# A change to a kernel

A Trainium2 kernel in raw Bass. Each change is traced through the code before it is run; then its result is given, and at the end why.

## The kernel

This version passes the check below. Parts that the changes do not touch are left out, as marked.

~~~python
import math
import concourse.bass as bass
from concourse import mybir
from contextlib import ExitStack
from dataclasses import dataclass
F32 = mybir.dt.float32
BF16 = mybir.dt.bfloat16
F32R = mybir.dt.float32r
I32 = mybir.dt.int32
ALU = mybir.AluOpType
ACT = mybir.ActivationFunctionType
AX = mybir.AxisListType
P = 128
# ... lines 14 to 33 left out
    def tile(self, half):
        return self.m + half * self.par
def step_at(n):
    return Step(n, n // 2, n % 2, (n // 2) % 2)
def graph_layers_kernel(nc, x, adj, ptr, Wq, bq, Wk, bk, Wv, bv, W, out):
    N, D = x.shape
    T = N // P
    HT = T // 2
    KD = D // P
    CH = 512
    BPC = CH // P
    NG = N // CH
    HALF = N // 2
    HC = HALF // CH
    NPTR = ptr.shape[0]
# ... lines 49 to 56 left out
    XW = D + 2
    HALFWAY = HT // 2
# ... lines 59 to 61 left out
    HALF_SCALE = 0.5 / float(D) ** 0.5
# ... lines 63 to 68 left out
    with ctx:
        def sb(name, shape, dt=F32):
            return ctx.enter_context(nc.sbuf_tensor(name, shape, dt))
        def sem(name):
            return ctx.enter_context(nc.semaphore(name))
# ... lines 74 to 77 left out
        w1 = sb("w1", [P, KD, D])
        bqk = sb("bqk", [P, 2, KD])
        junk = sb("junk", [P, 4, D], BF16)
        ident = sb("ident", [P, P])
        ident_b = sb("ident_b", [P, P], BF16)
        ones_b = sb("ones_b", [P, P], BF16)
        graph_col = sb("graph_col", [P, T])
# ... lines 85 to 87 left out
        ptr_f = sb("ptr_f", [P, NPTR])
        in_upper = sb("in_upper", [P, NPTR])
        below_end = sb("below_end", [P, NPTR])
        borders = sb("borders", [P, HT])
        border_hit = sb("border_hit", [P, HT])
        checks = sb("checks", [P, 4])
        fast = sb("fast", [P, 1], I32)
# ... lines 95 to 102 stand in the diff
        neg_top = sb("neg_top", [P, 2, 2])
        esum = sb("esum", [P, 2, 2, 2])
        tot = sb("tot", [P, 2])
# ... lines 106 to 112 left out
        v = [sb(f"v{i}", [P, T]) for i in range(9)]
        rec = sb("rec", [P, T])
        turn = sb("turn", [P, T])
# ... lines 116 to 121 stand in the diff
                             ("adjU", N * 4), ("small", 57 * P * 4)):
            region[name] = at
            at += -(-size_b // 32) * 32
        def place(name, shape, where, offset=0, dt=F32):
            return nc.alloc_sbuf_tensor_at(name, shape, dt, offset=region[where] + offset)
        values = place("values", [P, T, XW], "values")
# ... lines 128 to 134 stand in the diff
        def place_small(name, shape, dt=F32):
            words = 1
            for n in shape[1:]:
                words *= n
            first = next(small)
            for _ in range(-(-words // P) - 1):
                next(small)
            return place(name, shape, "small", first, dt)
        probT = place_small("probT", [P, 2, BPC, P])
        xt = place_small("xt", [P, 2, 2, D])
        x1 = place_small("x1", [P, 2, 2, XW])
        cent = place_small("cent", [P, 2, D])
# ... lines 147 to 153 stand in the diff
        far_part = place_small("far_part", [P, P])
        near_part = place_small("near_part", [P, P])
        q_low = place_small("q_low", [P, KD, P])
        stage_at = next(small)
        q_hi = place("q_hi", [P, KD, P], "small", stage_at, F32R)
        q_lo = place("q_lo", [P, KD, P], "small", stage_at + KD * P * 4, F32R)
        keysU_hi = place("keysU_hi", [P, KD, HALF], "keys", 0, F32R)
        keysU_lo = place("keysU_lo", [P, KD, HALF], "keys", KD * HALF * 4, F32R)
# ... lines 162 to 169 stand in the diff
        mask_c = place("mask_c", [P, CH], "scores")
        factor_c = place("factor_c", [P, CH], "scores", CH * 4)
        near_c = place("near_c", [P, CH], "scores", 2 * CH * 4)
        product = place("product", [P, T, XW], "low")
        X_hi = place("X_hi", [P, T, XW], "qx", 0, F32R)
# ... lines 175 to 185 left out
        qx_v = qx[:, :, :].rearrange("p (g j) c -> p g j c", j=BPC)
# ... lines 187 to 195 left out
        val_v = values[:, :, :].rearrange("p (g j) d -> p g j d", j=BPC)
        graph_t = graph_row[:, :].rearrange("p (t c) -> p t c", c=P)
        adjL_t = adjL[:, :, :].rearrange("p a (t c) -> p a t c", c=P)
        adjL_q = adjL[:, :, :].rearrange("p a (s f) -> p a s f", s=QD)
        first_adj = [adjL_q[:, 0], adj_1[:, :, :], adjL_q[:, 1], adj_3[:, :, :]]
        def psum(name, banks):
# ... lines 202 to 215 stand in the diff
        s_const = sem("vector_constants_ready")
        s_wt_ps = sem("weights_turned")
        s_wt_hi = sem("turned_weights_high_ready")
        s_wt = sem("turned_weights_ready")
        s_diag = sem("diag_ready")
        s_grow_ps = sem("graph_row_in_psum")
        s_grow = sem("graph_row_copied")
        s_fast = sem("path_chosen")
        s_var = sem("variance_ready")
        s_std = sem("deviation_ready")
        s_norm = sem("normalised")
        s_hT_ps = sem("h_turned")
        s_hT_hi = sem("hT_high_ready")
# ... lines 229 to 235 stand in the diff
        s_beside = sem("adj_upper_rest_in")
        s_adjL = [sem("adj_lower_in0"), sem("adj_lower_in1")]
        s_xt = [sem("x_pair_in0"), sem("x_pair_in1")]
# ... lines 239 to 241 left out
        s_qk_used = sem("scores_read")
        s_seen = sem("waits_carried_for_reduces")
        s_sync_seen = sem("waits_carried_for_addresses")
        s_maxU = sem("upper_maximum_ready")
        s_maxL = sem("lower_maximum_ready")
        s_expB = sem("upper_rest_exp_done")
        s_expU = sem("upper_exp_done")
# ... lines 249 to 268 left out
        g_qk_used = sem("general_scores_read")
# ... lines 270 to 296 left out
        def wait(eng, s, value):
            if not isinstance(value, int) or value > 0:
                eng.wait_ge(s, value)
# ... lines 300 to 326 left out
            return 16 * (s.n // 2 + 1) if isinstance(s.n, int) else s.n * 8 - 8 * s.par + 16
        block = ctx.enter_context(nc.Block())
        @block.sync
# ... lines 330 to 344 stand in the diff
            with sp.Fori(0, (NG - 2) // 2) as i:
                x_group(2 * i + 2, 0)
                x_group(2 * i + 3, 1)
            def x_pair(s):
                wait(sp, s_x1, 2 * s.n - 2)
                sp.dma_start(xt[:, s.par], x_halves[s.tile(HALFWAY)]).then_inc(s_xt[s.par], 16)
            def x1_store(s):
                sp.wait_ge(s_csq, s.n + 1)
                sp.dma_start(x1_halves[s.tile(HALFWAY)], x1[:, s.par]).then_inc(s_x1_out[s.par], 16)
# ... lines 354 to 362 left out
            def mean_adj(t, to, arrived):
                for a in (0, 2, 1, 3):
                    sp.dma_start(to[a * RB:(a + 1) * RB], adj_q[t, a]).then_inc(arrived, 16)
            sp.wait_ge(s_fast, 1)
            flag = sp.value_load(fast[0:1, 0:1], min_val=0, max_val=1)
            with sp.If(flag > 0):
                sp.dma_start(adjU[:, HALF:N], adj_t[HT][:, HALF:N]).then_inc(s_window, 16)
                sp.dma_start(adjU[:, 0:HALF], adj_t[HT][:, 0:HALF]).then_inc(s_beside, 16)
                sp.dma_start(adjL[:, 0], adj_t[0]).then_inc(s_adjL[0], 16)
                sp.wait_ge(s_v_ps, 2 * NG)
                def step(s):
                    nxt = s.plus(1)
                    if is_step(s, HT - 1):
# ... lines 376 to 379 left out
                        sp.wait_ge(s_qk_used, (HC + 1) * (HT - 1) + HC)
                        mean_adj(1, first_adj[1], d_adj_1)
                    else:
                        wait(sp, s_expL, s.n)
                        sp.dma_start(adjL[:, nxt.par], adj_t[nxt.tile(HALFWAY)]).then_inc(s_adjL[nxt.par], 16)
                        sp.wait_ge(s_qk_used, (HC + 1) * s.n + HC)
# ... lines 386 to 404 left out
            with sp.Else():
                sp.wait_ge(s_v_ps, 2 * NG)
                def pair(s):
                    x_pair(s)
                    for slot in range(2):
                        wait(sp, s_pT_ps, (2 * s.n + slot) * NG)
                        sp.dma_start(adjL[:, 0], adj_t[s.tile(HALFWAY) + HT * slot]).then_inc(g_adj, 16)
# ... lines 412 to 433 left out
            for g in range(NG):
                if g * BPC < FIRST_BATCH:
                    sp.wait_ge(s_out_first, g + 1)
                else:
                    sp.wait_ge(s_out, g + 1 - FIRST_BATCH // BPC)
                sp.dma_start(out_g[g], res[:, g * BPC:(g + 1) * BPC, 0:D]).then_inc(s_stored, 16)
            sp.wait_ge(s_stored, 16 * NG)
        @block.gpsimd
        def _(pool):
            pool.iota(row_no_i[:, :], pattern=[[P, T]], base=0, channel_multiplier=1).then_inc(s_rows, 1)
            pool.memset(ident[:, :], 0.0).then_inc(s_ident, 1)
            pool.memset(ones_b[:, :], 1.0).then_inc(s_ident, 1)
            pool.wait_ge(s_ident, 2)
            pool.affine_select(out=ident[:, :], in_=ident[:, :], compare_op=ALU.not_equal, fill=1.0, base=0,
                               pattern=[[-1, P]], channel_multiplier=1).then_inc(s_ident, 1)
            pool.memset(rec[:, :], 1.0)
            pool.memset(turn[:, :], 0.0)
# ... lines 451 to 457 stand in the diff
                always(pool)
                pool.tensor_copy(q_hi[:, :, :].rearrange("p k c -> p (k c)"), qx[:, t, 0:D])
                pool.drain()
                pool.tensor_tensor(q_lo[:, :, :].rearrange("p k c -> p (k c)"), qx[:, t, 0:D],
                                   q_hi[:, :, :].rearrange("p k c -> p (k c)").bitcast(F32), ALU.subtract)\
# ... lines 463 to 466 left out
            def points_whole(pieces):
                pool.wait_ge(s_scale, 1)
                for m, u in pieces:
# ... lines 470 to 475 left out
                    pool.tensor_tensor(X_lo[:, t, 0:D], product[:, t, 0:D], X_hi[:, t, 0:D].bitcast(F32),
                                       ALU.subtract).then_inc(s_early, 1)
# ... lines 478 to 486 left out
            with pool.If(flag > 0):
                def stage_pair(s):
                    wait(pool, s_qk, (HC + 1) * s.n)
                    stage(s.tile(HALFWAY) + HT)
                    stage_low(s.tile(HALFWAY))
                def mask_lower(s):
# ... lines 493 to 495 left out
                    pool.tensor_scalar(same[:, s.par, :], graph_t[:, low, :], graph_col[:, bass.ds(low, 1)], None,
                                       ALU.is_equal).then_inc(s_same, 1)
                    pool.drain()
                    wait(pool, s_maxL, s.n)
# ... lines 500 to 519 left out
                    if is_step(s, HT - 1):
                        points_whole(EARLY_PIECES[-4:])
# ... lines 522 to 528 stand in the diff
                def pair(s):
                    for slot in range(2):
                        wait(pool, g_qk, NG * (2 * s.n + slot))
                        stage(s.tile(HALFWAY) + HT * slot)
                        stage_low(s.tile(HALFWAY) + HT * slot)
                steps(pool, pair)
                points_whole(EARLY_PIECES)
                mean_part()
# ... lines 537 to 557 stand in the diff
                                            ident[:, :])
                last.then_inc(s_hT_ps, 1)
            def three(dst, a, b, a_cols, b_cols, k_first=True, k_last=True):
                for n, (i, j) in enumerate(((0, 0), (0, 1), (1, 0))):
# ... lines 562 to 608 stand in the diff
                wait(pe, s_mx, taken)
                for slot in range(2):
                    for k in range(KD):
                        last = pe.transpose(bank[b][:, (slot * KD + k) * P:(slot * KD + k + 1) * P],
                                            cent[:, slot, k * P:(k + 1) * P], ident[:, :])
# ... lines 614 to 623 left out
            def mean_chunk(t, par, q, n):
                if q == 0 and after(t, 3):
                    wait(pe, d_nom, t - 1)
# ... lines 627 to 717 left out
            with pe.Else():
                pe.wait_ge(s_v, 2 * NG)
                def pair(s):
                    for slot in range(2):
                        n = 2 * s.n + slot
                        pe.wait_ge(s_q, 2 * n + 2)
                        for c in range(NG):
                            wait(pe, g_qk_used, NG * n + c - 1)
# ... lines 726 to 736 left out
                        for c in range(NG):
                            wait(pe, s_pT, NG * n + c - 1)
# ... lines 739 to 743 left out
                            if c == 0:
                                wait(pe, s_x1, n - 1)
# ... lines 746 to 759 left out
                mean_part()
        @block.scalar
# ... lines 762 to 806 stand in the diff
                act.wait_ge(s_cT_ps, s.n + 1)
                act.copy(centT[:, s.mp].rearrange("p k u (h a) c -> p h a (k u) c", a=2)[:, :, s.par],
                         bank[b][:, :].rearrange("p (h n c) -> p h n c", h=2, c=RB)).then_inc(s_cT, 1)
            def cent_squares(s):
                act.wait_ge(s_cent, 2 * s.n + 2)
                always(act)
                for slot in range(2):
                    last = act.activation(junk[:, slot], cent[:, slot], ACT.Square,
                                          accum_out=x1[:, s.par, slot, D + 1:D + 2])
                last.then_inc(s_csq, 1)
            def product_out(s, b=7, to=product_slots):
# ... lines 818 to 821 left out
                for slot in range(2):
                    act.activation(junk[:, 2 + slot], bank[b][:, slot * D:(slot + 1) * D], ACT.Square,
                                   accum_out=sq2[:, kept + slot:kept + slot + 1])
                act.copy(to[:, two, s.m, 0:D], bank[b][:, :].rearrange("p (h d) -> p h d", h=2)).then_inc(s_mx, 1)
                act.drain()
                act.copy(msq_slots[:, two, s.m], sq2[:, kept:kept + 2]).then_inc(s_msq, 1)
            done = [0]
            def asked():
                done[0] += 1
                act.wait_ge(s_f, done[0])
# ... lines 832 to 835 left out
            def product_roots(batch):
                c = BATCH_COLS[batch]
                act.wait_ge(s_msq, 2 * BATCH_END[batch])
                act.activation(quarters(roots[:, 2])[c], msq_slots[c], ACT.Sqrt).then_inc(s_fa, 1)
            def points_high(m):
                for u in range(QD):
                    t = u * PAIRS + m
                    act.activation(X_hi[:, t, 0:D], product[:, t, 0:D], ACT.Copy, scale=v[8][:, t:t + 1]).then_inc(s_hi, 1)
            def point_logs(batch):
# ... lines 845 to 847 left out
                act.activation(quarters(v[5][:, :])[c], quarters(v[3][:, :])[c], ACT.Ln, scale=-1.0,
                               bias=ones[:, 0:1]).then_inc(s_fa, 1)
# ... lines 850 to 860 left out
            def mean_part():
# ... lines 862 to 931 left out
                for fn, src, dst in FINISH_FUNCTIONS:
                    function(fn, src, dst, mean_sq, slice(FIRST_BATCH, T))
            with act.If(flag > 0):
                def exp_upper_rest(s):
                    act.wait_ge(s_maxU, s.n + 1)
                    act.activation(adjU[:, 0:HALF], adjU[:, 0:HALF], ACT.Exp, scale=2.0 * FAR,
# ... lines 938 to 944 stand in the diff
                                   bias=neg_top[:, s.par, 0:1], accum_out=esum[:, s.par, 0, 1:2]).then_inc(s_own, 1)
                def exp_lower(s):
                    act.activation(adjL[:, s.par], adjL[:, s.par], ACT.Exp, scale=2.0 * FAR,
                                   bias=neg_top[:, s.par, 0:1], accum_out=esum[:, s.par, 0, 0:1]).then_inc(s_expL, 1)
                def step(s):
                    last_step = is_step(s, HT - 1)
                    for c in range(HC + 1):
# ... lines 952 to 962 left out
                        act.wait_ge(s_pT_ps, (HC + 1) * s.n + c + 1)
                        wait(act, s_pv, (HC + 1) * s.n + c - 1)
# ... lines 965 to 1004 left out
            with act.Else():
                def pair(s):
                    for slot in range(2):
                        n = 2 * s.n + slot
                        act.wait_ge(g_max, n + 1)
                        act.activation(adjL[:, 0, :], adjL[:, 0, :], ACT.Exp, scale=2.0, bias=neg_top[:, s.par, slot:slot + 1],
                                       accum_out=esum[:, s.par, slot, 0:1]).then_inc(g_exp, 1)
                        for c in range(NG):
                            act.wait_ge(s_pT_ps, NG * n + c + 1)
                            wait(act, s_pv, NG * n + c - 1)
# ... lines 1015 to 1023 left out
                act.copy(product[:, :, 0:D], qx[:, :, 0:D]).then_inc(g_moved, 1)
# ... lines 1025 to 1031 left out
                    adj_high(n)
                act.wait_ge(s_norms[1], 16 * QD * (PAIRS - BATCH_END[0]))
                norm_roots(1)
# ... lines 1035 to 1062 stand in the diff
                dve.memset(borders[:, i:i + 1], float((i + 1) * P))
            dve.wait_ge(s_rows, 1)
# ... lines 1065 to 1132 stand in the diff
                wait(dve, s_x1_out[s.par], 16 * s.m)
                dve.scalar_tensor_tensor(out=x1[:, s.par, slot, 0:D], in0=bank[b][:, 0:D], scalar=tot[:, slot:slot + 1],
                                         in1=xt[:, s.par, slot], op0=ALU.mult, op1=ALU.add).then_inc(s_x1, 1)
            def centre(s):
# ... lines 1137 to 1144 left out
                wait(dve, s_cT_ps, s.n)
                wait(dve, s_csq, s.n)
# ... lines 1147 to 1417 left out
            with dve.If(flag > 0):
                def scores_upper(s, between=None):
                    dve.wait_ge(s_window, 16 * s.n + 16)
                    wait(dve, s_pT_ps, (HC + 1) * (s.n - 2) + HC)
                    for c in range(HC):
                        if c >= 2 and between is not None:
                            between(c)
                        dve.wait_ge(s_qk, (HC + 1) * s.n + c + 1)
                        dve.sem_inc(s_seen, 1)
                        dve.tensor_tensor_reduce(out=scores[:, s.par, c * CH:(c + 1) * CH],
                                                 in0=adjU[:, HALF + c * CH:HALF + (c + 1) * CH],
                                                 in1=bank[1 + (s.par * (HC + 1) + c) % 2][:, :], scale=1.0,
                                                 scalar=-3.0e38, op0=ALU.add, op1=ALU.max,
                                                 accum_out=mx[:, c:c + 1]).then_inc(s_qk_used, 1)
                def scores_lower(s):
# ... lines 1433 to 1451 stand in the diff
                    dve.drain()
                    wait(dve, s_pT_ps, (HC + 1) * (s.n - 1))
                    dve.sem_inc(s_seen, 1)
                    dve.tensor_tensor_reduce(out=own[:, s.par, :], in0=far_part[:, :], in1=near_part[:, :], scale=1.0,
                                             scalar=-3.0e38, op0=ALU.add, op1=ALU.max, accum_out=top[:, :])
# ... lines 1457 to 1524 left out
            with dve.Else():
                def pair(s):
                    for slot in range(2):
                        n = 2 * s.n + slot
                        dve.wait_ge(g_adj, 16 * n + 16)
                        for c in range(NG):
                            cols = slice(c * CH, (c + 1) * CH)
                            dve.tensor_scalar(mask_c[:, :], graph_row[:, cols],
                                              graph_col[:, bass.ds(s.tile(HALFWAY) + HT * slot, 1)], None, ALU.is_equal)
# ... lines 1534 to 1540 stand in the diff
                            dve.tensor_tensor_reduce(out=adjL[:, 0, cols], in0=adjL[:, 0, cols], in1=near_c[:, :], scale=1.0,
                                                     scalar=-3.0e38, op0=ALU.add, op1=ALU.max, accum_out=mx[:, c:c + 1])
                            dve.drain()
                        dve.tensor_reduce(top[:, :], mx[:, 0:NG], AX.X, ALU.max)
                        dve.drain()
                        dve.tensor_scalar(neg_top[:, s.par, slot:slot + 1], top[:, :], -2.0, None, ALU.mult).then_inc(g_max, 1)
                        dve.wait_ge(g_exp, n + 1)
                        for c in range(NG):
                            cols = slice(c * CH, (c + 1) * CH)
                            dve.tensor_scalar(mask_c[:, :], graph_row[:, cols],
                                              graph_col[:, bass.ds(s.tile(HALFWAY) + HT * slot, 1)], None, ALU.is_equal)
# ... lines 1552 to 1589 left out
~~~

## The check

Each version is built for the chip and then run in the instruction-level simulator with its race detector on. The run must end, and the outputs must be finite and agree with the reference within bounds. A version can fail by a data race, a semaphore race, a deadlock, NaN or inf, wrong values, a read of memory that it has not written, or a refusal by the build. The simulator fills memory that was never written with NaN and refuses most reads of bytes that still belong to an earlier tile.

## Change 1, to the kernel above

~~~diff
--- before.py
+++ after.py
@@ -95,8 +95,8 @@
         ln_eps = sb("ln_eps", [P, 1])
         ones = sb("ones", [P, 1])
         bnst = sb("bnst", [P, BPC, 6])
-        mv = sb("mv", [P, BPC, 2])
-        rstd = sb("rstd", [P, BPC])
+        mv = sb("mv", [P, 2, BPC, 2])
+        rstd = sb("rstd", [P, 2, BPC])
         mx = sb("mx", [P, 8])
         top = sb("top", [P, 1])
         least = sb("least", [P, 1])
@@ -116,6 +116,8 @@
         sgn = sb("sgn", [P, 2, 2])
         size = sb("size", [P, 2, 2])
         norms_in = sb("norms_in", [P, T, 2])
+        bias_q, row_w = sgn[:, 0, :], size
+        up_bias = mx[:, HC:HC + 2]
         region, at = {}, -(-nc.sbuf_base // 32) * 32
         for name, size_b in (("keys", 2 * KD * HALF * 4), ("low", HT * XW * 4), ("values", T * XW * 4), ("qx", T * XW * 4),
                              ("graph", N * 2), ("adjL", 2 * N * 4), ("scores", 2 * HALF * 4),
@@ -128,7 +130,7 @@
         qx = place("qx", [P, T, XW], "qx")
         graph_row = place("graph_row", [P, N], "graph", dt=BF16)
         xin = place("xin", [P, 2, BPC, D], "adjL", N * 4)
-        w_raw = place("w_raw", [P, 3, KD, D], "scores")
+        w_raw = place("w_raw", [P, 3, KD, D], "keys")
         counts = place("counts", [P, T, NPTR], "adjU")
         border_eq = place("border_eq", [P, HT, NPTR], "adjL")
         small = iter(range(0, 57 * P * 4, P * 4))
@@ -147,7 +149,7 @@
         centT_at = next(small)
         small = iter(range(centT_at + 2 * KD * QD * P * 4, 57 * P * 4, P * 4))
         centT = place("centT", [P, 2, KD, QD, QD, RB], "small", centT_at)
-        bv_row = place("bv_row", [P, 2, D], "small", centT_at)
+        bv_row = place("bv_row", [P, XW], "small", centT_at)
         diag = place("diag", [P, 2, CH], "small", centT_at + 2 * D * 4, BF16)
         own = place_small("own", [P, 2, P])
         same = place_small("same", [P, 2, P])
@@ -162,8 +164,8 @@
         keysL = place("keysL", [P, HT, XW], "low")
         hT_hi = place("hT_hi", [P, 2, KD, CH], "scores", 0, F32R)
         hT_lo = place("hT_lo", [P, 2, KD, CH], "scores", 2 * KD * CH * 4, F32R)
-        wT_hi = place("wT_hi", [P, 3, KD, D], "adjL", N * 4 + 2 * BPC * D * 4, F32R)
-        wT_lo = place("wT_lo", [P, 3, KD, D], "small", 0, F32R)
+        wT_hi = place("wT_hi", [P, 2, KD, XW], "adjL", N * 4 + 2 * BPC * D * 4, F32R)
+        wT_lo = place("wT_lo", [P, 2, KD, XW], "small", 0, F32R)
         adjL = place("adjL", [P, 2, N], "adjL")
         adjU = place("adjU", [P, N], "adjU")
         scores = place("scores", [P, 2, HALF], "scores")
@@ -202,14 +204,24 @@
             return ctx.enter_context(nc.psum_tensor(name, [P, banks * CH], F32))
         bank0, bank12, bank34, bank5, bank67 = (
             psum(name, n) for name, n in (("bank0", 1), ("bank12", 2), ("bank34", 2), ("bank5", 1), ("bank67", 2)))
+        value_banks = [a[:, :].rearrange("p (j c) -> p j c", j=2)[:, :, 0:XW] for a in (bank34, bank67)]
         bank = [bank0[:, :], bank12[:, 0:CH], bank12[:, CH:2 * CH], bank34[:, 0:CH], bank34[:, CH:2 * CH],
                 bank5[:, :], bank67[:, 0:CH], bank67[:, CH:2 * CH]]
         turned = [bank12[:, :], turned_1[:, :], bank34[:, :], turned_3[:, :]]
         mean_bank = [bank[5], bank[0]]
         first_mean_bank = [bank[5], bank[6], bank[7], bank[0]]
         s_ptr = sem("ptr_in")
-        s_w = sem("weights_in")
-        s_small = sem("biases_and_last_weights_in")
+        s_wqk = sem("weights_of_queries_and_keys_in")
+        s_wv = sem("weights_of_values_in")
+        s_bias = sem("biases_of_queries_and_keys_in")
+        s_bv = sem("bias_of_values_in")
+        s_w1 = sem("last_weights_in")
+        s_wide = sem("query_bias_spread")
+        s_fold_ps = sem("folded_weights_in_psum")
+        s_rest_ps = sem("folded_biases_in_psum")
+        s_col = sem("graph_numbers_ready")
+        s_rstd = sem("reciprocal_deviation_ready")
+        s_kl = sem("lower_keys_ready")
         s_xin = [sem("x_group_in0"), sem("x_group_in1")]
         s_ident = sem("ident_ready")
         s_rows = sem("row_numbers_ready")
@@ -229,7 +241,6 @@
         s_hT = sem("hT_ready")
         s_kq_ps = sem("keys_queries_in_psum")
         s_kq = sem("keys_queries_copied")
-        s_key_lo = sem("upper_keys_low_ready")
         s_v_ps = sem("values_in_psum")
         s_v = sem("values_copied")
         s_window = sem("adj_upper_window_in")
@@ -330,15 +341,15 @@
         def _(sp):
             sp.dma_start(ptr_i[:, :], ptr.rearrange("(a k) -> a k", a=1).partition_broadcast(P)).then_inc(s_ptr, 16)
             sp.dma_start(xin[:, 0], x_g[0]).then_inc(s_xin[0], 16)
-            for n, w in enumerate((Wq, Wk, Wv)):
-                sp.dma_start(w_raw[:, n], w.rearrange("(h p) d -> p h d", p=P)).then_inc(s_w, 16)
+            sp.dma_start(w_raw[:, 0], Wq.rearrange("(h p) d -> p h d", p=P)).then_inc(s_wqk, 16)
+            sp.dma_start(w_raw[:, 1], Wk.rearrange("(h p) d -> p h d", p=P)).then_inc(s_wqk, 16)
+            sp.dma_start(w_raw[:, 2], Wv.rearrange("(h p) d -> p h d", p=P)).then_inc(s_wv, 16)
             with nc.allow_non_contiguous_dma(reason="biases, one column each"):
-                sp.dma_start(bqk[:, 0], bq.rearrange("(h p) -> p h", p=P)).then_inc(s_small, 16)
-                sp.dma_start(bqk[:, 1], bk.rearrange("(h p) -> p h", p=P)).then_inc(s_small, 16)
-            for j in range(2):
-                sp.dma_start(bv_row[:, j], bv.rearrange("(a d) -> a d", a=1).partition_broadcast(P)).then_inc(s_small, 16)
-            sp.dma_start(w1[:, :, :], W.rearrange("(k p) d -> p k d", p=P)).then_inc(s_small, 16)
+                sp.dma_start(bqk[:, 0], bq.rearrange("(h p) -> p h", p=P)).then_inc(s_bias, 16)
+                sp.dma_start(bqk[:, 1], bk.rearrange("(h p) -> p h", p=P)).then_inc(s_bias, 16)
+            sp.dma_start(bv_row[:, 0:D], bv.rearrange("(a d) -> a d", a=1).partition_broadcast(P)).then_inc(s_bv, 16)
             sp.dma_start(xin[:, 1], x_g[1]).then_inc(s_xin[1], 16)
+            sp.dma_start(w1[:, :, :], W.rearrange("(k p) d -> p k d", p=P)).then_inc(s_w1, 16)
             def x_group(g, par):
                 sp.wait_ge(s_hT_ps, g - 1)
                 sp.dma_start(xin[:, par], x_g[g]).then_inc(s_xin[par], 16)
@@ -451,7 +462,30 @@
             pool.drain()
             pool.tensor_copy(X_hi[:, :, D + 1], rec[:, :])
             pool.tensor_copy(X_lo[:, :, D + 1], turn[:, :])
-            pool.wait_ge(s_kq, 2 * KD * NG // 2 + KD)
+            def normalise(g):
+                par = g % 2
+                pool.wait_ge(s_rstd, g + 1)
+                for j in range(BPC):
+                    last = pool.tensor_scalar(xin[:, par, j, :], xin[:, par, j, :], mv[:, par, j, 0:1],
+                                              rstd[:, par, j:j + 1], ALU.subtract, ALU.mult)
+                last.then_inc(s_norm, 1)
+            def diagonal(g):
+                pool.wait_ge(s_col, 1)
+                wait(pool, s_grow_ps, g - 1)
+                for j in range(BPC):
+                    t = g * BPC + j
+                    last = pool.tensor_scalar(diag[:, g % 2, j * P:(j + 1) * P], ident_b[:, :],
+                                              graph_col[:, t:t + 1], None, ALU.mult)
+                last.then_inc(s_diag, 1)
+            normalise(0)
+            normalise(1)
+            diagonal(0)
+            for g in range(NG):
+                if g < NG - 2:
+                    normalise(g + 2)
+                if g < NG - 1:
+                    diagonal(g + 1)
+            pool.wait_ge(s_kq, KD * (NG // 2 + 1))
             pool.wait_ge(s_fast, 1)
             flag = pool.value_load(fast[0:1, 0:1], min_val=0, max_val=1)
             def stage(t):
@@ -522,7 +556,7 @@
                 stage_pair(step_at(0))
                 pool.wait_ge(s_grow, NG)
                 mask_lower(step_at(0))
-                pool.wait_ge(s_kq, 2 * KD * NG)
+                pool.wait_ge(s_kq, KD * NG)
                 steps(pool, step)
                 mean_part()
             with pool.Else():
@@ -537,21 +571,41 @@
         @block.tensor
         def _(pe):
             pe.wait_ge(s_ident, 3)
-            pe.wait_ge(s_w, 16 * 3)
-            for n in range(3):
+            pe.wait_ge(s_wqk, 16 * 2)
+            for k in range(KD):
                 for h in range(KD):
-                    for k in range(KD):
-                        last = pe.transpose(bank[2 + n][:, k * D + h * P:k * D + (h + 1) * P],
-                                            w_raw[:, n, h, k * P:(k + 1) * P], ident[:, :])
-                last.then_inc(s_wt_ps, 1)
+                    last = pe.matmul(bank[2][:, k * D:(k + 1) * D], w_raw[:, 0, h, k * P:(k + 1) * P], w_raw[:, 1, h, :],
+                                     start=(h == 0), stop=(h == KD - 1))
+            last.then_inc(s_fold_ps, 1)
+            pe.wait_ge(s_wv, 16)
+            for h in range(KD):
+                for k in range(KD):
+                    last = pe.transpose(bank[3][:, k * D + h * P:k * D + (h + 1) * P],
+                                        w_raw[:, 2, h, k * P:(k + 1) * P], ident[:, :])
+            last.then_inc(s_wt_ps, 1)
+            def folded_biases():
+                pe.wait_ge(s_wide, 1)
+                for k in range(KD):
+                    for h in range(KD):
+                        pe.matmul(bank[4][:, k:k + 1], w_raw[:, 1, h, k * P:(k + 1) * P], bqk[:, 0, h:h + 1],
+                                  start=(h == 0), stop=(h == KD - 1))
+                for k in range(KD):
+                    for h in range(KD):
+                        pe.matmul(bank[4][:, KD + k:KD + k + 1], w_raw[:, 0, h, k * P:(k + 1) * P], bqk[:, 1, h:h + 1],
+                                  start=(h == 0), stop=(h == KD - 1))
+                for h, wide in enumerate((near_part, far_part)):
+                    last = pe.matmul(bank[4][:, 2 * KD:2 * KD + 1], wide[:, :], bqk[:, 1, h:h + 1], start=(h == 0),
+                                     stop=(h == KD - 1))
+                last.then_inc(s_rest_ps, 1)
             def graph_numbers(g):
                 pe.wait_ge(s_diag, g + 1)
-                pe.wait_ge(s_kq, 4 * g + 1)
+                pe.wait_ge(s_kq, KD * g + 1)
                 pe.matmul(bank[2][:, :], ones_b[:, :], diag[:, g % 2, :], start=True, stop=True)\
                   .then_inc(s_grow_ps, 1)
             def turn_h(g, par):
                 pe.wait_ge(s_norm, g + 1)
                 wait(pe, s_hT, KD * g)
+                wait(pe, s_kl, KD * min(g, NG // 2))
                 for k in range(KD):
                     for j in range(BPC):
                         last = pe.transpose(bank[k][:, j * P:(j + 1) * P], xin[:, par, j, k * P:(k + 1) * P],
@@ -562,47 +616,49 @@
                     last = pe.matmul(dst, a[i][a_cols], b[j][b_cols], start=(k_first and n == 0),
                                      stop=(k_last and n == 2))
                 return last
-            hT_parts, wT_parts = (hT_hi, hT_lo), (wT_hi, wT_lo)
+            wT_parts = (wT_hi, wT_lo)
             every = slice(None)
+            q_parts, keysU_parts = (q_hi, q_lo), (keysU_hi, keysU_lo)
             def project(g, par):
+                gu = g - NG // 2
+                if gu < 0:
+                    parts, h_cols = (hT_hi, hT_lo), lambda k, a, b: (every, par, k, slice(a, b))
+                else:
+                    parts, h_cols = keysU_parts, lambda k, a, b: (every, k, slice(gu * CH + a, gu * CH + b))
                 pe.wait_ge(s_hT, KD * (g + 1))
-                for w in range(2):
-                    for h in range(KD):
-                        i = w * KD + h
-                        wait(pe, s_kq, 4 * g + i - 3)
-                        if i == 0:
-                            wait(pe, s_grow, g)
-                        if w == 1 and g > NG // 2:
-                            pe.wait_ge(s_key_lo, KD * (g - NG // 2 - 1) + h + 1)
-                        for k in range(KD):
-                            last = three(bank[2 + i][:, :], wT_parts, hT_parts,
-                                         (every, w, k, slice(h * P, (h + 1) * P)), (every, par, k, every),
-                                         k == 0, k == KD - 1)
-                        last.then_inc(s_kq_ps, 1)
-                if g < NG - 1:
-                    turn_h(g + 1, 1 - par)
+                for h in range(KD):
+                    wait(pe, s_kq, KD * (g - 1) + h + 1)
+                    if h == 0:
+                        pe.wait_ge(s_wt, 1)
+                        wait(pe, s_grow, g)
+                    for k in range(KD):
+                        last = three(bank[(2, 5)[h]][:, :], wT_parts, parts, (every, 0, k, slice(h * P, (h + 1) * P)),
+                                     h_cols(k, 0, CH), k == 0, k == KD - 1)
+                    last.then_inc(s_kq_ps, 1)
+                    if h == 0 and g < NG - 1:
+                        turn_h(g + 1, 1 - par)
+                pe.wait_ge(s_wt, 3)
                 for b in range(2):
                     if b == 1:
                         graph_numbers(g)
                     wait(pe, s_v, 2 * g + b - 1)
                     for j in range(2):
                         for k in range(KD):
-                            last = three(bank[6 + b][:, j * D:(j + 1) * D], hT_parts, wT_parts,
-                                         (every, par, k, slice((2 * b + j) * P, (2 * b + j + 1) * P)),
-                                         (every, 2, k, every), k == 0, k == KD - 1)
+                            last = three(value_banks[b][:, j, :], parts, wT_parts,
+                                         h_cols(k, (2 * b + j) * P, (2 * b + j + 1) * P),
+                                         (every, 1, k, every), k == 0, k == KD - 1)
                     last.then_inc(s_v_ps, 1)
             turn_h(0, 0)
-            pe.wait_ge(s_wt, 3)
+            folded_biases()
             for g in range(NG - 1):
                 project(g, g % 2)
             pe.wait_ge(s_fast, 1)
             flag = pe.value_load(fast[0:1, 0:1], min_val=0, max_val=1)
             project(NG - 1, (NG - 1) % 2)
             pe.wait_ge(s_grow, NG)
-            pe.wait_ge(s_kq, 4 * NG)
-            pe.wait_ge(s_key_lo, KD * NG // 2)
-            pe.wait_ge(s_small, 16 * 5)
-            q_parts, keysU_parts = (q_hi, q_lo), (keysU_hi, keysU_lo)
+            pe.wait_ge(s_kq, KD * NG)
+            pe.wait_ge(s_kl, KD * NG // 2)
+            pe.wait_ge(s_w1, 16)
             def turn_cent(s, taken, b=7):
                 pe.wait_ge(s_cent, 2 * s.n + 2)
                 wait(pe, s_cT, s.n)
@@ -762,45 +818,44 @@
         def _(act):
             def deviation(g):
                 act.wait_ge(s_var, g + 1)
-                act.activation(rstd[:, :], mv[:, :, 1], ACT.Sqrt, bias=ln_eps[:, 0:1]).then_inc(s_std, 1)
+                act.activation(rstd[:, g % 2], mv[:, g % 2, :, 1], ACT.Sqrt, bias=ln_eps[:, 0:1]).then_inc(s_std, 1)
             def relu_h(g, par):
                 act.wait_ge(s_hT_ps, g + 1)
-                wait(act, s_v_ps, 2 * g - 2)
+                gu = g - NG // 2
+                if gu < 0:
+                    wait(act, s_v_ps, 2 * g - 2)
                 for k in range(KD):
-                    act.activation(hT_hi[:, par, k, :], bank[k][:, :], ACT.Relu).then_inc(s_hT_hi, 1)
-            def keys_queries(g):
-                for w in range(2):
-                    for h in range(KD):
-                        act.wait_ge(s_kq_ps, 4 * g + w * KD + h + 1)
-                        src = bank[2 + w * KD + h][:, :]
-                        gu = g - NG // 2
-                        if w == 0:
-                            ins = act.activation(qx_v[:, g, :, h * P:(h + 1) * P],
-                                                 src.rearrange("p (j c) -> p j c", j=BPC), ACT.Identity,
-                                                 bias=bqk[:, 0, h:h + 1], scale=HALF_SCALE)
-                        elif gu < 0:
-                            ins = act.activation(keysL[:, g * BPC:(g + 1) * BPC, h * P:(h + 1) * P],
-                                                 src.rearrange("p (j c) -> p j c", j=BPC), ACT.Identity,
-                                                 bias=bqk[:, 1, h:h + 1])
-                        else:
-                            ins = act.activation(keysU_hi[:, h, gu * CH:(gu + 1) * CH], src, ACT.Identity,
-                                                 bias=bqk[:, 1, h:h + 1])
-                        ins.then_inc(s_kq, 1)
+                    to = hT_hi[:, par, k, :] if gu < 0 else keysU_hi[:, k, gu * CH:(gu + 1) * CH]
+                    act.activation(to, bank[k][:, :], ACT.Relu).then_inc(s_hT_hi, 1)
+            def keys_lower(g):
+                for k in range(KD):
+                    act.wait_ge(s_hT, KD * g + k + 1)
+                    act.activation(keysL[:, g * BPC:(g + 1) * BPC, k * P:(k + 1) * P],
+                                   bank[k][:, :].rearrange("p (j c) -> p j c", j=BPC), ACT.Relu).then_inc(s_kl, 1)
+            def queries(g, h):
+                act.wait_ge(s_kq_ps, KD * g + h + 1)
+                act.activation(qx_v[:, g, :, h * P:(h + 1) * P], bank[(2, 5)[h]][:, :].rearrange("p (j c) -> p j c", j=BPC),
+                               ACT.Identity, bias=bias_q[:, h:h + 1], scale=HALF_SCALE).then_inc(s_kq, 1)
             def project(g, par):
-                if 0 < g < NG - 1:
-                    deviation(g + 1)
-                keys_queries(g)
+                queries(g, 0)
                 if g < NG - 1:
                     relu_h(g + 1, 1 - par)
+                if g < NG - 2:
+                    deviation(g + 2)
+                queries(g, 1)
+                if g + 1 < NG // 2:
+                    keys_lower(g + 1)
                 act.wait_ge(s_grow_ps, g + 1)
                 act.copy(graph_row[:, g * CH:(g + 1) * CH], bank[2][:, :]).then_inc(s_grow, 1)
             deviation(0)
-            for n in range(3):
-                act.wait_ge(s_wt_ps, n + 1)
-                act.copy(wT_hi[:, n].rearrange("p k d -> p (k d)"), bank[2 + n][:, :]).then_inc(s_wt_hi, 1)
+            act.wait_ge(s_fold_ps, 1)
+            act.copy(wT_hi[:, 0, :, 0:D], bank[2][:, :].rearrange("p (k d) -> p k d", k=KD)).then_inc(s_wt_hi, 1)
             relu_h(0, 0)
+            deviation(1)
+            act.wait_ge(s_wt_ps, 1)
+            act.copy(wT_hi[:, 1, :, 0:D], bank[3][:, :].rearrange("p (k d) -> p k d", k=KD)).then_inc(s_wt_hi, 1)
+            keys_lower(0)
             act.wait_ge(s_const, 1)
-            deviation(1)
             for g in range(NG):
                 project(g, g % 2)
             def cent_copy(s, b=7):
@@ -938,7 +993,7 @@
                                    bias=neg_top[:, s.par, 1:2], accum_out=esum[:, s.par, 1, 0:1]).then_inc(s_expB, 1)
                 def exp_upper(s):
                     act.activation(scores[:, s.par, :], scores[:, s.par, :], ACT.Exp, scale=2.0,
-                                   bias=neg_top[:, s.par, 1:2], accum_out=esum[:, s.par, 1, 1:2]).then_inc(s_expU, 1)
+                                   bias=up_bias[:, s.par:s.par + 1], accum_out=esum[:, s.par, 1, 1:2]).then_inc(s_expU, 1)
                 def exp_own(s):
                     act.wait_ge(s_maxL, s.n + 1)
                     act.activation(own[:, s.par, :], own[:, s.par, :], ACT.Exp, scale=2.0,
@@ -1035,28 +1090,48 @@
                 mean_part()
         @block.vector
         def _(dve):
-            def statistics(g, par):
+            def statistics(g):
+                par = g % 2
                 dve.wait_ge(s_xin[par], 16 * (g // 2 + 1))
                 for j in range(BPC):
                     dve.bn_stats(bnst[:, j, :], xin[:, par, j, :])
+                wait(dve, s_norm, g - 1)
                 dve.drain()
                 for j in range(BPC):
-                    last = dve.bn_aggr(mv[:, j, :], bnst[:, j, :])
+                    last = dve.bn_aggr(mv[:, par, j, :], bnst[:, j, :])
                 last.then_inc(s_var, 1)
-            def normalise(g, par):
+            def inverse(g):
                 dve.wait_ge(s_std, g + 1)
-                dve.reciprocal(rstd[:, :], rstd[:, :])
-                dve.drain()
-                for j in range(BPC):
-                    last = dve.tensor_scalar(xin[:, par, j, :], xin[:, par, j, :], mv[:, j, 0:1], rstd[:, j:j + 1],
-                                             ALU.subtract, ALU.mult)
-                last.then_inc(s_norm, 1)
+                dve.reciprocal(rstd[:, g % 2], rstd[:, g % 2]).then_inc(s_rstd, 1)
             def low_h(g, par):
+                gu = g - NG // 2
                 for k in range(KD):
                     dve.wait_ge(s_hT_hi, KD * g + k + 1)
-                    dve.scalar_tensor_tensor(out=hT_lo[:, par, k, :], in0=bank[k][:, :], scalar=0.0,
-                                             in1=hT_hi[:, par, k, :].bitcast(F32), op0=ALU.max,
+                    if gu < 0:
+                        to, hi = hT_lo[:, par, k, :], hT_hi[:, par, k, :]
+                    else:
+                        to, hi = keysU_lo[:, k, gu * CH:(gu + 1) * CH], keysU_hi[:, k, gu * CH:(gu + 1) * CH]
+                    dve.scalar_tensor_tensor(out=to, in0=bank[k][:, :], scalar=0.0, in1=hi.bitcast(F32), op0=ALU.max,
                                              op1=ALU.subtract).then_inc(s_hT, 1)
+            def weights_low(n):
+                dve.wait_ge(s_wt_hi, n + 1)
+                dve.tensor_tensor(wT_lo[:, n, :, 0:D], bank[2 + n][:, :].rearrange("p (k d) -> p k d", k=KD),
+                                  wT_hi[:, n, :, 0:D].bitcast(F32), ALU.subtract).then_inc(s_wt, 1)
+            def graph_borders():
+                dve.tensor_tensor(border_eq[:, :, :], borders[:, :].unsqueeze(2).to_broadcast([P, HT, NPTR]),
+                                  ptr_f[:, :].unsqueeze(1).to_broadcast([P, HT, NPTR]), ALU.is_equal)
+                dve.tensor_scalar(in_upper[:, :], ptr_f[:, :], float(HALF), None, ALU.is_gt)
+                dve.tensor_scalar(below_end[:, :], ptr_f[:, :], float(N), None, ALU.is_lt)
+                dve.drain()
+                dve.tensor_reduce(border_hit[:, :], border_eq[:, :, :], AX.X, ALU.max)
+                dve.tensor_tensor(in_upper[:, :], in_upper[:, :], below_end[:, :], ALU.mult)
+                dve.drain()
+                dve.tensor_reduce(checks[:, 0:1], border_hit[:, :], AX.X, ALU.add)
+                dve.tensor_reduce(checks[:, 1:2], in_upper[:, :], AX.X, ALU.add)
+                dve.drain()
+                dve.tensor_tensor(checks[:, 2:3], checks[:, 0:1], checks[:, 1:2], ALU.subtract)
+                dve.drain()
+                dve.tensor_scalar(fast[:, :], checks[:, 2:3], float(HT), None, ALU.is_ge).then_inc(s_fast, 1)
             dve.memset(ln_eps[:, :], LN_EPS)
             dve.memset(ones[:, :], 1.0)
             for i in range(HT):
@@ -1065,68 +1140,51 @@
             dve.tensor_copy(row_no[:, :], row_no_i[:, :])
             dve.wait_ge(s_ident, 3)
             dve.tensor_copy(ident_b[:, :], ident[:, :])
-            dve.drain()
-            statistics(0, 0)
-            normalise(0, 0)
-            for n in range(3):
-                dve.wait_ge(s_wt_hi, n + 1)
-                dve.tensor_tensor(wT_lo[:, n].rearrange("p k d -> p (k d)"), bank[2 + n][:, :],
-                                  wT_hi[:, n].rearrange("p k d -> p (k d)").bitcast(F32), ALU.subtract)\
-                   .then_inc(s_wt, 1)
-            low_h(0, 0)
-            dve.wait_ge(s_small, 16 * 5)
-            dve.tensor_scalar(bqk[:, 0], bqk[:, 0], HALF_SCALE, None, ALU.mult).then_inc(s_const, 1)
-            statistics(1, 1)
-            normalise(1, 1)
             dve.wait_ge(s_ptr, 16)
             dve.tensor_copy(ptr_f[:, :], ptr_i[:, :])
             dve.drain()
             dve.tensor_tensor(counts[:, :, :], row_no[:, :].unsqueeze(2).to_broadcast([P, T, NPTR]),
                               ptr_f[:, :].unsqueeze(1).to_broadcast([P, T, NPTR]), ALU.is_ge)
+            statistics(0)
+            inverse(0)
+            dve.tensor_reduce(graph_col[:, :], counts[:, :, :], AX.X, ALU.add).then_inc(s_col, 1)
+            dve.wait_ge(s_bias, 16 * 2)
+            for h, wide in enumerate((near_part, far_part)):
+                last = dve.tensor_scalar(wide[:, :], ones_b[:, :], bqk[:, 0, h:h + 1], None, ALU.mult)
+            last.then_inc(s_wide, 1)
+            weights_low(0)
+            statistics(1)
+            low_h(0, 0)
+            inverse(1)
+            dve.wait_ge(s_rest_ps, 1)
+            dve.tensor_scalar(bias_q[:, :], bank[4][:, 0:KD], HALF_SCALE, None, ALU.mult).then_inc(s_const, 1)
+            dve.tensor_scalar(row_w[:, :, :], bank[4][:, KD:2 * KD].unsqueeze(2).to_broadcast([P, KD, 2]), HALF_SCALE, None,
+                              ALU.mult)
+            dve.tensor_scalar(bv_row[:, D:XW], bank[4][:, 2 * KD:2 * KD + 1].to_broadcast([P, 2]), HALF_SCALE, None, ALU.mult)
+            weights_low(1)
             dve.drain()
-            dve.tensor_reduce(graph_col[:, :], counts[:, :, :], AX.X, ALU.add)
-            dve.tensor_tensor(border_eq[:, :, :], borders[:, :].unsqueeze(2).to_broadcast([P, HT, NPTR]),
-                              ptr_f[:, :].unsqueeze(1).to_broadcast([P, HT, NPTR]), ALU.is_equal)
-            dve.tensor_scalar(in_upper[:, :], ptr_f[:, :], float(HALF), None, ALU.is_gt)
-            dve.tensor_scalar(below_end[:, :], ptr_f[:, :], float(N), None, ALU.is_lt)
+            dve.tensor_copy(wT_hi[:, 1, :, D:XW], row_w[:, :, :])
             dve.drain()
-            dve.tensor_reduce(border_hit[:, :], border_eq[:, :, :], AX.X, ALU.max)
-            dve.tensor_tensor(in_upper[:, :], in_upper[:, :], below_end[:, :], ALU.mult)
-            dve.drain()
-            dve.tensor_reduce(checks[:, 0:1], border_hit[:, :], AX.X, ALU.add)
-            dve.tensor_reduce(checks[:, 1:2], in_upper[:, :], AX.X, ALU.add)
-            dve.drain()
-            dve.tensor_tensor(checks[:, 2:3], checks[:, 0:1], checks[:, 1:2], ALU.subtract)
-            dve.drain()
-            dve.tensor_scalar(fast[:, :], checks[:, 2:3], float(HT), None, ALU.is_ge).then_inc(s_fast, 1)
-            def diagonal(g):
-                wait(dve, s_grow_ps, g - 1)
-                for j in range(BPC):
-                    t = g * BPC + j
-                    last = dve.tensor_scalar(diag[:, g % 2, j * P:(j + 1) * P], ident_b[:, :],
-                                             graph_col[:, t:t + 1], None, ALU.mult)
-                last.then_inc(s_diag, 1)
+            dve.tensor_tensor(wT_lo[:, 1, :, D:XW], row_w[:, :, :], wT_hi[:, 1, :, D:XW].bitcast(F32), ALU.subtract)\
+               .then_inc(s_wt, 1)
+            dve.wait_ge(s_bv, 16)
             def project(g, par):
-                diagonal(g)
-                if 0 < g < NG - 1:
-                    statistics(g + 1, 1 - par)
-                    normalise(g + 1, 1 - par)
-                gu = g - NG // 2
-                if gu >= 0:
-                    for h in range(KD):
-                        dve.wait_ge(s_kq, 4 * g + KD + h + 1)
-                        dve.scalar_tensor_tensor(out=keysU_lo[:, h, gu * CH:(gu + 1) * CH], in0=bank[2 + KD + h][:, :],
-                                                 scalar=bqk[:, 1, h:h + 1],
-                                                 in1=keysU_hi[:, h, gu * CH:(gu + 1) * CH].bitcast(F32),
-                                                 op0=ALU.add, op1=ALU.subtract).then_inc(s_key_lo, 1)
+                if g < NG - 2:
+                    statistics(g + 2)
                 if g < NG - 1:
                     low_h(g + 1, 1 - par)
+                if g < NG - 2:
+                    inverse(g + 2)
                 for b in range(2):
                     dve.wait_ge(s_v_ps, 2 * g + b + 1)
-                    dve.tensor_tensor(val_v[:, g, 2 * b:2 * b + 2, 0:D], bank[6 + b][:, :].rearrange("p (j d) -> p j d", j=2),
-                                      bv_row[:, :, :], ALU.add).then_inc(s_v, 1)
+                    dve.tensor_tensor(val_v[:, g, 2 * b:2 * b + 2, 0:D + 1], value_banks[b][:, :, 0:D + 1],
+                                      bv_row[:, 0:D + 1].unsqueeze(1).to_broadcast([P, 2, D + 1]), ALU.add).then_inc(s_v, 1)
+                if g == 1:
+                    graph_borders()
             for g in range(NG):
                 project(g, g % 2)
+            def row_part(t):
+                return values[:, bass.ds(t, 1), D]
             def attend(groups, s, slot, b):
                 dve.wait_ge(s_pv, groups)
                 dve.wait_ge(s_xt[s.par], turns(s))
@@ -1433,19 +1491,25 @@
                     dve.drain()
                     dve.wait_ge(s_same, s.n + 1)
                     dve.wait_ge(s_qk, (HC + 1) * s.n + HC + 1)
-                    dve.tensor_tensor(near_part[:, :], same[:, s.par, :], bank[1 + (s.par * (HC + 1) + HC) % 2][:, 0:P],
-                                      ALU.mult).then_inc(s_qk_used, 1)
-                def maximum(par, slot, done):
+                    dve.scalar_tensor_tensor(out=near_part[:, :], in0=bank[1 + (s.par * (HC + 1) + HC) % 2][:, 0:P],
+                                             scalar=row_part(s.tile(HALFWAY)), in1=same[:, s.par, :], op0=ALU.add,
+                                             op1=ALU.mult).then_inc(s_qk_used, 1)
+                def maximum(par, slot, done, row=None):
                     dve.drain()
                     dve.scalar_tensor_tensor(out=top[:, :], in0=least[:, :], scalar=FAR, in1=top[:, :],
                                              op0=ALU.mult, op1=ALU.max)
                     dve.drain()
+                    if row is not None:
+                        dve.tensor_scalar(up_bias[:, par:par + 1], top[:, :], row, -2.0, ALU.subtract, ALU.mult)
                     dve.tensor_scalar(neg_top[:, par, slot:slot + 1], top[:, :], -2.0, None, ALU.mult).then_inc(done, 1)
                 def maximum_upper(s):
                     dve.wait_ge(s_beside, 16 * s.n + 16)
                     dve.tensor_reduce(least[:, :], adjU[:, 0:HALF], AX.X, ALU.min)
                     dve.tensor_reduce(top[:, :], mx[:, 0:HC], AX.X, ALU.max)
-                    maximum(s.par, 1, s_maxU)
+                    row = row_part(s.tile(HALFWAY) + HT)
+                    dve.drain()
+                    dve.tensor_scalar(top[:, :], top[:, :], row, None, ALU.add)
+                    maximum(s.par, 1, s_maxU, row)
                 def maximum_lower(s):
                     dve.wait_ge(s_adjL[s.par], turns(s))
                     dve.wait_ge(s_pushed, s.n + 1)
@@ -1534,7 +1598,9 @@
                             dve.drain()
                             dve.tensor_scalar(factor_c[:, :], mask_c[:, :], 1.0 - FAR, FAR, ALU.mult, ALU.add)
                             dve.wait_ge(g_qk, NG * n + c + 1)
-                            dve.tensor_tensor(near_c[:, :], mask_c[:, :], bank[1 + c % 2][:, :], ALU.mult).then_inc(g_qk_used, 1)
+                            dve.scalar_tensor_tensor(out=near_c[:, :], in0=bank[1 + c % 2][:, :],
+                                                     scalar=row_part(s.tile(HALFWAY) + HT * slot), in1=mask_c[:, :],
+                                                     op0=ALU.add, op1=ALU.mult).then_inc(g_qk_used, 1)
                             dve.drain()
                             dve.tensor_tensor(adjL[:, 0, cols], adjL[:, 0, cols], factor_c[:, :], ALU.mult)
                             dve.drain()
~~~

### Trace

1. Hunks in order.
- `mv`, `rstd` gain a parity axis.
- Aliases: `bias_q`=`sgn[:,0,:]`, `row_w`=`size`, `up_bias`=`mx[:, HC:HC+2]`.
- `w_raw` moves from "scores" to "keys".
- `bv_row` becomes [P, XW].
- `wT_hi`, `wT_lo` become [P,2,KD,XW].
- `value_banks` over banks 3/4 and 6/7; new semaphores.
- `s_key_lo` removed.
- Sync: one semaphore per load group.
- Pool: takes `normalise` and `diagonal`; `s_kq` wait rescaled.
- Pool: `s_kq` wait becomes `KD*NG`.
- PE: folded weights in bank 2, Wv transposes in bank 3, `folded_biases` in bank 4, `s_kl` wait.
- PE `project`: queries in banks 2 and 5, values XW wide.
- ACT: `keys_lower`, `queries`, `relu_h` into `keysU_hi`.
- `exp_upper` uses `up_bias`.
- DVE: `statistics`, `inverse`, `weights_low`, `graph_borders`.
- DVE prologue reordered, `row_part` added.
- Fast and general paths add the row term.

2. Sizes. `bank[2]` is viewed as `p (k d)` with k=KD over 512 columns, and `(near_part, far_part)` is enumerated over h, so KD=2, D=256, XW=258, BPC=4. N is not printed; counts stay in g. `w_raw` takes 6144 bytes; `keysU_hi` is first written by `relu_h(NG//2)`, after `s_hT_ps`, which follows every PE read of `w_raw` in matmul order. `bv_row` is 1032 bytes, below `diag` at 2048. `wT_lo` is 4128 bytes, less than the former 6144. Each value output is 258 columns in one bank.

3. Is `ln_eps` ready for `deviation(0)`? ACT waits `s_var>=1`, incremented on `bn_aggr` after `dve.drain()` in `statistics(0)`, which follows the memset. Closed by that drain. `counts` is written before `statistics(0)` and reduced after it, so the same drain covers it; `ident_b` is drained before `s_col`.

4. Parity of `mv` and `rstd`. `statistics(2)` overwrites `mv[:,0]`, read by pool `normalise(0)` and ACT `deviation(0)`. `wait(dve, s_norm, g - 1)` gives `s_norm>=1`; `deviation(0)` is covered by `inverse(0)` waiting `s_std>=1`. `deviation(2)` writes `rstd[:,0]` after `s_var>=3`, which follows the same `s_norm` wait. Pool reads `mv` after `s_rstd`, downstream of `s_std` and `s_var`. Is `bnst` rewritten while `bn_aggr(g-1)` reads it? `inverse(g-1)` waits `s_std>=g`, downstream of `s_var>=g`, and precedes `statistics(g)`: order 0: stats, inverse; 1: stats, low_h, inverse; project(0): stats(2). It holds on every trip.

5. Bank 2. Fold writes, ACT copies after `s_fold_ps`, DVE `weights_low(0)` reads after `s_wt_hi>=1`, PE overwrites in `project(0)` after `s_wt>=1`. `graph_numbers(g)` waits `s_kq>=2g+1`, the read by `queries(g,0)`. Group g+1 waits `s_grow>=g+1`. Bank 5: `s_kq >= 2(g-1)+2 = 2g` is `queries(g-1,1)`. All readers are ordered before the next write.

6. Banks 0/1 now have three readers. `relu_h` (ACT) increments `s_hT_hi`, `low_h` (DVE) waits for it, `keys_lower` waits `s_hT>=2g+k+1`, and `turn_h(g)` waits `s_hT>=2g` and `s_kl>=2*min(g,NG//2)`. `keys_lower` runs for 0..NG//2-1, total NG, equal to `KD*NG//2`. The readers of a bank run in series.

7. Banks 3 and 4 in the prologue. The Trainium skill, "PSUM — Partial Sum Buffer", states that two engines in one bank and quadrant collide, reads included. ACT's copy of bank 3 overlaps at most DVE's reads of bank 4, a different bank. `weights_low(1)` reads bank 3 after `s_wt_hi>=2`. In bank 4 five groups open one after another; each `start=True` clears bits, not data, and each earlier group has already closed. PE overwrites banks 3/4 after `s_wt>=3`. Increments: `weights_low(0)`, `weights_low(1)`, final subtract, total 3, the last behind two drains that cover the bank 4 reads. The waits are for 1 and 3, both unambiguous on one engine. `row_w` is drained before its copy; `bv_row[:, D:XW]` is drained before the value add, and `s_bv` covers columns 0:D.

8. Deadlock in the prologue? PE `turn_h(0)` needs `s_norm>=1`: pool after `s_rstd>=1`, DVE `inverse(0)`, ACT `deviation(0)`; none needs PE. `folded_biases` needs `s_wide`, issued before `weights_low(0)`. ACT order: bank 2 copy, `relu_h(0)`, `deviation(1)` (needs `statistics(1)`, after `weights_low(0)`, already satisfiable), bank 3 copy, `keys_lower(0)`, `s_const` (DVE after `inverse(1)` and `s_rest_ps`). No cycle.

9. Steady state, g=0. PE: queries h=0, `turn_h(1)` (needs `s_norm>=2`, `s_hT>=2`, `s_kl>=2`, all prologue), h=1, values. DVE `statistics(2)` needs `x_group(2)`, which needs `s_hT_ps>=1`. ACT `relu_h(1)` precedes `deviation(2)`; DVE `low_h(1)` precedes `inverse(2)`. Pool `diagonal(0)` follows `normalise(1)`. g=1: `graph_numbers(1)` needs `diagonal(1)`, behind `normalise(2)`, behind `inverse(2)`, which sits before DVE's `s_v_ps` waits of project(0). `statistics(3)` needs `s_hT_ps>=2` from PE project(0). `relu_h(2)` waits `s_v_ps>=2`, protecting `hT_hi[:,0]`; `low_h(2)` inherits it. `diagonal(2)` waits `s_grow_ps>=1`. Last trip: `s_kq` reaches 2NG, `s_v` 2NG, `s_norm` NG, `s_diag` NG, matching the waits.

10. `s_fast` now fires in DVE project(1); PE waits only before project(NG-1). Sync waits for it after the last `x_group`, which needs `s_hT_ps>=NG-2`; no cycle. The `adjU` load overwrites `counts`, reduced long before `graph_borders`' drains. `border_eq` (`adjL` offset 0) is read before `s_fast`. `xin` sits at N*4, apart from it.

11. Pool neighbours. `X_hi`/`X_lo` column copies precede `normalise`, as they preceded the former wait. `q_hi` and `q_low` staging lies in "small" beyond `wT_lo`'s 4128 bytes? `probT` takes 8 units (4096 bytes), `xt` follows; their writers come after `s_v_ps>=2NG` or `s_kq>=2NG`. Stage wait 2(NG//2+1) covers groups 0..NG//2, holding tiles 0 and HT. `near_part`/`far_part` are rewritten only after `s_rest_ps`. Pool operands are all SBUF.

12. Algebra. Bank 2 holds Wq^T Wk, so the query is h·WqᵀWk + Wkᵀbq, dotted with relu(h) keys. The remainder (h·Wqᵀbk + bq·bk), scaled, lands in `values[:, t, D]` with nodes on partitions. Lower and general paths add it before the mask. Upper: `top` gains `row`; `up_bias = -2(top-row)`, so exp(2s+2row-2top), consistent with `neg_top`.

13. `up_bias` aliases `mx[:, HC:HC+2]`; `scores_upper` writes only 0:HC, and the general path does not use it. It is written before the `s_maxU` increment on DVE, and `exp_upper` follows `exp_upper_rest`'s wait. Reuse at n+2 follows `s_pT_ps` for step n in `scores_upper`. `row_part` is a scalar sliced with `bass.ds` in `tensor_scalar` and `scalar_tensor_tensor`; the Trainium skill does not say whether waits attach to these. Writers of `sgn`, `size`, and the width of the probability-times-values matmul are in lines left out.

14. Weighing. No printed line gives a certain fault; counts balance and the algebra agrees. The riskiest new access is PE's overwrite of banks 3/4 after the prologue reads, closed by `pe.wait_ge(s_wt, 3)`. Residual risks: refusal of the fp32 one-column matmuls, 258-wide F32R operands or the `bass.ds` scalars, then an alias clash in omitted lines. A pass is forecast.

Verdict before the run: it passes the check (chance of passing: 62 in 100).

### Result

The version passed the check. It also gave the right result on a Trainium2 chip.

## Why change 1 passed

A near version failed with a data race:

~~~text
PsumBankConflict: PSUM bank conflict (core 0): DVE READ(bank0) and the earlier Activation READ(bank0) both use PSUM bank 0, partitions 0-31, and nothing orders them: the earlier instruction is Activation instruction #7 and engine DVE is only synchronized with Activation instructions through #3.
Prior Instruction I-9918 : ACT Activation out=[dt.float32@keysL_72_set:[[4128, 128], [258, 4], [1, 128]]] in=[dt.float32@bank0_set:[[512, 128], [1, 512]], 0, 1, 0] func=ActivationFunctionType.Relu  update:S[lower_keys_ready]++1
[cut]
~~~

From that version to this one:

~~~diff
--- before.py
+++ after.py
@@ -830,4 +830,5 @@
             def keys_lower(g):
                 for k in range(KD):
+                    act.wait_ge(s_hT, KD * g + k + 1)
                     act.activation(keysL[:, g * BPC:(g + 1) * BPC, k * P:(k + 1) * P],
                                    bank[k][:, :].rearrange("p (j c) -> p j c", j=BPC), ACT.Relu).then_inc(s_kl, 1)
@@ -1177,6 +1178,6 @@
                 for b in range(2):
                     dve.wait_ge(s_v_ps, 2 * g + b + 1)
-                    dve.tensor_tensor(val_v[:, g, 2 * b:2 * b + 2, :], value_banks[b],
-                                      bv_row[:, :].unsqueeze(1).to_broadcast([P, 2, XW]), ALU.add).then_inc(s_v, 1)
+                    dve.tensor_tensor(val_v[:, g, 2 * b:2 * b + 2, 0:D + 1], value_banks[b][:, :, 0:D + 1],
+                                      bv_row[:, 0:D + 1].unsqueeze(1).to_broadcast([P, 2, D + 1]), ALU.add).then_inc(s_v, 1)
                 if g == 1:
                     graph_borders()
~~~

Change 1 gives banks 0 and 1 a third reader. After `turn_h` fills `bank[k]`, ACT `relu_h` reads it, DVE `low_h` reads it after `s_hT_hi`, and the new ACT `keys_lower` reads it again. The Trainium skill, "PSUM — Partial Sum Buffer", states that two engines on one bank and quadrant at once raise a collision error, reads against reads included, and that colliding readers mostly get wrong data. The message applies the same rule.

The line that holds is `act.wait_ge(s_hT, KD * g + k + 1)`. With KD=2, g=0, it waits for 1 before bank 0 and 2 before bank 1, exactly the increments on the two `low_h(0, 0)` reads. It makes no cycle: those reads wait on `s_hT_hi` from `relu_h`, earlier on ACT, and no printed DVE wait ahead of them needs that `keys_lower`. The next PE write is held by `s_hT` and `s_kl` in `turn_h`.

The near version lacks that wait; the other hunk only narrows the value add, which reads banks 3, 4, 6 and 7, not bank 0. Its message names the ACT Relu into `keysL` that increments `lower_keys_ready`, ACT instruction #7. Counting `deviation(0)`, the bank 2 copy, two `relu_h`, `deviation(1)`, the bank 3 copy, the seventh is `keys_lower(0)`, k=0. DVE was synchronized through #3, the `relu_h` read of bank 0. Its wait before `low_h(0, 0)`, k=0, reaches #3 and the next one, for k=1, reaches #4, so the DVE side is that k=0 read, although the message is cut before it names it. The kernel before the change had only two readers, chained by `s_hT_hi`.

The trace in hindsight. Step 6 decided it: it quoted the `s_hT` wait in `keys_lower` and put the three readers in series. Step 14 ranked the bank 3/4 overwrite as riskiest; the near run broke at bank 0.

Step 7 is false in "ACT's copy of bank 3 overlaps at most DVE's reads of bank 4". That copy needs only `s_wt_ps>=1` after `deviation(1)`, so it can also run beside the `low_h(0, 0)` reads of banks 0 and 1. No fault follows, since those are other banks than bank 3.

The result settles the step 14 doubts: one-column fp32 matmuls, 258-wide F32R operands and the `bass.ds` scalars built and ran, and the aliases did no harm. Steps 11 and 13 rested on left-out lines, step 11 on the unprinted writer of `probT`; the writer of `xt`, `x_pair`, is printed.

To carry over. When a change adds a reader of a PSUM bank that another engine already reads, check for a wait that orders the two reads, not only the waits against the matmul that writes the bank.
